# A change to a kernel

A Trainium2 kernel in raw Bass. Each change is traced through the code before it is run; then its result is given, and at the end why.

## The inputs

From the reference program:

~~~python
kernel_name = 'mk_adj_preln_d1_adj_r2_1c3452'
~~~

The reference program's inputs, by name, type and shape:

~~~text
x: float32 [2048, 256]
adj: int32 [2048, 2048]
nodemask: int32 [2048]
L0_gnn_h_target: float32 [2048, 256]
L0_gnn_ln1_scale: float32 [256]
L0_gnn_ln1_bias: float32 [256]
L0_gnn_Wq: float32 [256, 256]
L0_gnn_bq: float32 [256]
L0_gnn_Wk: float32 [256, 256]
L0_gnn_bk: float32 [256]
L0_gnn_Wv: float32 [256, 256]
L0_gnn_bv: float32 [256]
L0_gnn_Wo: float32 [256, 256]
L0_gnn_bo: float32 [256]
L0_gnn_ln2_scale: float32 [256]
L0_gnn_ln2_bias: float32 [256]
L0_gnn_W1: float32 [256, 1024]
L0_gnn_W2: float32 [1024, 256]
~~~

## The kernel

This version passes the check below. Parts that the changes do not touch are left out, as marked.

~~~python
from contextlib import ExitStack
import concourse.bass as bass
from concourse import mybir
F32 = mybir.dt.float32
F32R = mybir.dt.float32r
BF16 = mybir.dt.bfloat16
I32 = mybir.dt.int32
ACT = mybir.ActivationFunctionType
ALU = mybir.AluOpType
AX_X = mybir.AxisListType.X
P = 128
HEADS = 8
HD = 32
# ... lines 14 to 16 left out
CHUNK = 512
TILES = CHUNK // P
RING = 8
SLOTS = 2
RSQRT_GUESS = 0x5F3759DF
NEWTON = 3
def graph_attention(nc, x, adj, nodemask, h_target, ln1_scale, ln1_bias, Wq, bq, Wk, bk, Wv, bv, Wo, bo,
                    ln2_scale, ln2_bias, W1, W2, out):
    S, D = x.shape
    FF = W1.shape[1]
    NCH = S // CHUNK
    ST = S // P
    DC = D // P
    FC = FF // P
    GROUPS = D // P
    PER = P // HD
# ... lines 33 to 35 left out
    AUX = 3 * HD
    KROWS = AUX + 2
    QSCALE = float(HD) ** -0.5
    STACKS = 16 * 3 * PER
    HALF = ST // 2
# ... lines 41 to 43 left out
    TAKEN = [i for i in range(ST) if i not in ADDED]
# ... lines 45 to 48 left out
    x_rows = x.rearrange("(n p) d -> p n d", p=P)
# ... lines 50 to 57 left out
    with ExitStack() as ctx:
        def sb(name, shape, dt, scope=ctx):
            return scope.enter_context(nc.sbuf_tensor(name, shape, dt))
        def sem(name):
            return ctx.enter_context(nc.semaphore(name))
        slot = [ctx.enter_context(nc.psum_tensor(f"slot{i}", [P, 2, CHUNK], F32)) for i in range(SLOTS)]
        acc = ctx.enter_context(nc.psum_tensor("acc", [P, 2, CHUNK], F32))
        side = ctx.enter_context(nc.psum_tensor("side", [P, 2, CHUNK], F32))
        side4 = side[:].rearrange("p a (b c) -> p (a b) c", c=D)
        acc4 = acc[:].rearrange("p a (b c) -> p (a b) c", c=D)
        ident = sb("ident", [P, P], F32)
        zeros = ident[0:2, P - ZROW:P]
        ones = sb("ones", [P, HD], F32)
        headsum = sb("headsum", [P, P], BF16)
        gamma1 = sb("gamma1", [P, DC], F32)
        beta1 = sb("beta1", [P, DC], F32)
        nodes = sb("nodes", [P, ST], F32)
        kbias = sb("kbias", [P, GROUPS], F32)
        qbias = sb("qbias", [P, GROUPS], F32)
# ... lines 77 to 91 left out
        V = sb("V", [P, ST, D], F32, att)
        early = att.enter_context(ExitStack())
        xs = sb("xs", [P, ST, D], F32, early)
        sb("even_halves", [P, 2, ST, CHUNK], BF16, early)
        w_raw = sb("w_raw", [P, 3, DC, D], F32, early)
        wk_hi = sb("wk_hi", [P, DC, D], F32R, early)
        wk_lo = sb("wk_lo", [P, DC, D], F32R, early)
        wv_hi = sb("wv_hi", [P, DC, D], F32R, early)
        wv_lo = sb("wv_lo", [P, DC, D], F32R, early)
        vbias = sb("vbias", [P, D], F32, early)
        qbias_in = sb("qbias_in", [P, GROUPS], F32, early)
        nm_int = sb("nm_int", [P, ST], I32, early)
        early.close()
        qst = sb("qst", [P, 2, HEADS, CHUNK], F32R, att)
        maskT = sb("maskT", [P, 2, ST, CHUNK], BF16, att)
        rows = sb("rows", [P, TILES, D], F32, att)
        with ExitStack() as parts:
            late_hi = sb("late_hi", [P, DC, CHUNK], F32R, parts)
            late_lo = sb("late_lo", [P, DC, CHUNK], F32R, parts)
        proj = sb("proj", [P, GROUPS, CHUNK], F32, att)
        proj_hi = sb("proj_hi", [P, GROUPS, CHUNK], F32, att)
        adj_raw = sb("adj_raw", [P, S], BF16, att)
        evac = sb("evac", [P, CHUNK], F32, att)
        wq_hi = sb("wq_hi", [P, DC, D], F32R, att)
        wq_lo = sb("wq_lo", [P, DC, D], F32R, att)
# ... lines 117 to 124 stand in the diff
            moments_s = sb("moments_s", [P, 2, ST, 2], F32, early2)
            rstd_s = sb("rstd_s", [P, 2, ST, 1], F32, early2)
            shift_s = sb("shift_s", [P, ST, 1], F32, early2)
# ... lines 128 to 133 stand in the diff
        mneg = proj[0:TILES * HEADS, 0, 0:P]
        mrow = proj[0:TILES * HEADS, 1, 0:2 * P].bitcast(F32R).rearrange("p (a t) -> p a t", a=2)
        qcopy = [turned_full, proj_hi[:]]
        att.close()
        ffn = ctx.enter_context(ExitStack())
# ... lines 139 to 145 left out
        ht = sb("ht", [P, TILES, D], F32, ffn)
        gamma1_row = sb("gamma1_row", [P, D], F32, ffn)
        beta1_row = sb("beta1_row", [P, D], F32, ffn)
        obias = sb("obias", [P, D], F32, ffn)
        gamma2 = sb("gamma2", [P, D], F32, ffn)
# ... lines 151 to 170 left out
        w2_hi = sb("w2_hi", [P, FC, D], F32R, ffn)
        w2_lo = sb("w2_lo", [P, FC, D], F32R, ffn)
        sb("odd_mask", [P, ST, CHUNK], BF16, ffn)
        w1_raw = sb("w1_raw", [P, DC, FF], F32, ffn)
        w2_raw = w1_raw[:].rearrange("p c n -> p (c n)").rearrange("p (f d) -> p f d", f=FC)
        wo_raw = sb("wo_raw", [P, DC, D], F32, ffn)
        wo_hi = sb("wo_hi", [P, DC, D], F32R, ffn)
        wo_lo = sb("wo_lo", [P, DC, D], F32R, ffn)
        sums = sb("sums", [P, HEADS * S // P], F32, ffn)
        no_edge = sb("no_edge", [P, HEADS * S // P], F32, ffn)
        params_in = sem("params_in")
        nodes_in = sem("nodes_in")
        consts = sem("consts")
        pool_made = sem("pool_made")
# ... lines 185 to 190 stand in the diff
        x_rest_in = sem("x_rest_in")
        norm_a = sem("norm_a")
        rectified = sem("rectified")
        norm_b = sem("norm_b")
        k_turned = sem("k_turned")
        k_affine = sem("k_affine")
        k_masked = sem("k_masked")
        k_hi = sem("k_hi")
        k_lo = sem("k_lo")
        k_projected = sem("k_projected")
        k_out = sem("k_out")
        k_squared = sem("k_squared")
        k_split_hi = sem("k_split_hi")
        k_split_lo = sem("k_split_lo")
        k_stacked = sem("k_stacked")
        v_projected = sem("v_projected")
        v_ready = sem("v_ready")
        k_norms = sem("k_norms")
        k_norm_max = sem("k_norm_max")
        rows_in = sem("rows_in")
        norm_t = sem("norm_t")
        ht_kept = sem("ht_kept")
        turned = sem("turned")
        affine_out = sem("affine_out")
        hi_ready = sem("hi_ready")
        lo_ready = sem("lo_ready")
        projected = sem("projected")
        proj_out = sem("proj_out")
        squared = sem("squared")
        split_hi = sem("split_hi")
        split_lo = sem("split_lo")
# ... lines 222 to 281 left out
        gate = {n: sem(f"gate_{n}") for n in ("sp", "pool", "dve", "pe")}
        block = ctx.enter_context(nc.Block())
        def three(mm, dst, a_hi, a_lo, b_hi, b_lo, first, last):
            mm(dst, a_hi, b_hi, start=first, stop=False)
            mm(dst, a_hi, b_lo, start=False, stop=False)
            return mm(dst, a_lo, b_hi, start=False, stop=last)
# ... lines 288 to 290 left out
        def layer_stats(dve, src, st, mo, rs, n, signal, base):
# ... lines 292 to 304 left out
            dve.wait_ge(signal, done + 2)
            nc.vector.tensor_scalar(rs.bitcast(I32), rs.bitcast(I32), -1, RSQRT_GUESS, ALU.mult, ALU.add
                                    ).then_inc(signal, 1)
            dve.wait_ge(signal, done + 3)
            for k in range(NEWTON):
                nc.vector.tensor_tensor(ne, rs, rs, ALU.mult).then_inc(signal, 1)
                dve.wait_ge(signal, done + 4 + 3 * k)
                nc.vector.scalar_tensor_tensor(out=ne, in0=va, scalar=-0.5, in1=ne, op0=ALU.mult, op1=ALU.mult
                                               ).then_inc(signal, 1)
                dve.wait_ge(signal, done + 5 + 3 * k)
                nc.vector.scalar_tensor_tensor(out=rs, in0=ne, scalar=1.5, in1=rs, op0=ALU.add, op1=ALU.mult
                                               ).then_inc(signal, 1)
                dve.wait_ge(signal, done + 6 + 3 * k)
        def layer_apply(src, mo, rs, n, signal):
            for t in range(n):
                nc.vector.tensor_scalar(src[:, t, :], src[:, t, :], mo[:, t, 0:1], rs[:, t, :],
                                        ALU.subtract, ALU.mult).then_inc(signal, 1)
# ... lines 322 to 326 left out
        EARLY_COLS = (NCH - 1) * CHUNK
        def packed(saved_sums, part):
            ts = slice(0, EARLY_COLS) if part == 0 else slice(EARLY_COLS, S)
# ... lines 330 to 336 left out
        KBUF = [(proj, proj_hi), (proj_odd, proj_hi_odd)]
# ... lines 338 to 342 left out
        def _(sp):
            def after(semaphore, value):
                sp.wait_ge(semaphore, value)
                sp.sem_inc(gate["sp"], 1)
            def turn_mask(c, t, par):
                after(adj_in, 16 * (c * TILES + t + 1))
                if isinstance(c, int) and c == 0:
                    dst = mask_flat[:, 0:ST, t * P:(t + 1) * P]
                else:
                    dst = mask_flat[:, bass.ds(par * ST, ST), t * P:(t + 1) * P]
                sp.dma_start_transpose(dst, adj_raw[:]).then_inc(mask_turned, 16)
            def keep_rows(src, c):
# ... lines 355 to 364 stand in the diff
                        sp.dma_start(qst_flat[HD * part:HD * part + HD, heads, :].bitcast(F32),
                                     src[HD * j:HD * j + HD, :, :]).then_inc(stacked, 16)
                heads = slice(base, base + HEADS) if isinstance(c, int) else bass.ds(base, HEADS)
                dst = qst_flat[AUX:KROWS, heads, :].bitcast(F32).rearrange("r h t -> r (h t)")
                sp.dma_start(dst.rearrange("r (k z) -> r k z", z=ZROW),
# ... lines 370 to 373 left out
            def find_maximum(c, general):
                with sp.If(general):
                    after(stacked, STACKS * (c + 1))
                    after(norms, c + 1)
                    for k in range(HEADS // 2):
                        if k > 1:
                            after(max_masked, (c * HEADS // 2 + k - 1) * TILES * PAIRS * 2)
# ... lines 381 to 385 left out
                    for t in range(TILES):
                        for part in range(2):
                            sp.dma_start(
                                qst_flat[AUX + part:AUX + part + 1, bass.ds(qpart(c), HEADS),
                                         t * P:(t + 1) * P].bitcast(F32),
                                mrow[t * HEADS:(t + 1) * HEADS, part, :].bitcast(F32)).then_inc(max_stacked, 16)
# ... lines 392 to 395 left out
            def save_context(c, g):
                G = c * GROUPS + g
                after(evacuated, 2 * (G + 1) + 1)
                sp.dma_start(ctx_saved[g * P:(g + 1) * P, cols(c)], evac[:]).then_inc(saved, 16)
                after(evacuated, 2 * (G + 1) + 2)
                sp.dma_start(sums_saved[g * PER:(g + 1) * PER, cols(c)], evac[0:P:HD, :]).then_inc(saved, 16)
            def load_sums(part):
                sp.dma_start(sums[:, places(part)], packed(sums_saved, part)).then_inc(sums_in, 16)
            def store_inverses(part):
                sp.wait_ge(inverted, INV * (part + 1))
                sp.dma_start(packed(inverse_saved, part), sums[:, places(part)]).then_inc(inverses_out, 16)
            def column(v):
# ... lines 408 to 428 stand in the diff
            keep_rows(rows_first, 0)
            stack_queries(0)
            sp.sem_inc(saved, 32)
            sp.wait_ge(flag_ready, 2)
            general = load_flag()
            sp.sem_inc(flag_read, 1)
            find_maximum(0, general)
            def front(c):
                after(norms, c)
                after(max_turned, c)
                sp.dma_start(rows[:], ht_rows[:, of_chunk(c), :]).then_inc(rows_in, 16)
                after(mask_tested, 4 * c)
                after(masked, (c - 1) * UNITS + SLOTS + 1)
                turn_mask(c, 0, c % 2)
                keep_rows(rows, c)
                turn_mask(c, 1, c % 2)
                turn_mask(c, 2, c % 2)
                save_context(c - 1, 0)
                after(scored, (c - 1) * UNITS + 1)
# ... lines 448 to 457 left out
            sp.wait_ge(stacked, STACKS * NCH)
# ... lines 459 to 472 left out
            def load_mix(c):
                for g in range(GROUPS):
                    heads = inverse_saved[g * PER:(g + 1) * PER, cols(c)]
                    sp.dma_start(dT[:, g, :], heads[:, None, :].to_broadcast([PER, HD, CHUNK])).then_inc(mix_in, 16)
# ... lines 477 to 493 left out
            sp.dma_start(xr[:], x_rows[:, 0:TILES, :]).then_inc(x_in, 16)
# ... lines 495 to 503 left out
            def load_x(c):
                after(xy_ready, c)
                sp.dma_start(xr[:], x_rows[:, of_chunk(c), :]).then_inc(x_in, 16)
# ... lines 507 to 519 left out
        def _(pool):
            def after(semaphore, value):
                pool.wait_ge(semaphore, value)
                pool.sem_inc(gate["pool"], 1)
            def load_adj(c, t, first=False):
                if not first:
                    after(mask_turned, 16 * (c * TILES + t))
                pool.dma_start(adj_raw[:], adj_rows[bass.ds(c * TILES + t, 1)].rearrange("o p s -> (o p) s")
                               ).then_inc(adj_in, 16)
            load_adj(0, 0, first=True)
            pool.dma_start(node_row[:], nodemask.rearrange("(o s) -> o s", o=1).to_broadcast([P, S])
                           ).then_inc(nodes_in, 16)
            nc.gpsimd.memset(ident[:], 0.0).then_inc(pool_made, 1)
            nc.gpsimd.memset(ones[:], 1.0).then_inc(pool_made, 1)
            nc.gpsimd.memset(headsum[:], 0.0).then_inc(pool_made, 1)
            pool.wait_ge(pool_made, 3)
            nc.gpsimd.affine_select(out=ident[:], in_=ident[:], compare_op=ALU.not_equal, fill=1.0, base=0,
                                    pattern=[[-1, P]], channel_multiplier=1).then_inc(pool_made, 1)
            for j in range(PER):
                pool.wait_ge(pool_made, 4 + j)
                nc.gpsimd.memset(headsum[HD * j:HD * j + HD, HD * j:HD * j + HD], 1.0).then_inc(pool_made, 1)
            pool.wait_ge(pool_made, 4 + PER)
# ... lines 542 to 566 stand in the diff
            def queries_lo(c):
                pool.wait_ge(squared, c + 1)
                pool.wait_ge(split_hi, c + 1)
                nc.gpsimd.tensor_tensor(proj[:].bitcast(F32R), proj[:], proj_hi[:], ALU.subtract
                                        ).then_inc(split_lo, 1)
            def find_maximum(c, general):
                with pool.If(general):
                    for k in range(HEADS // 2):
                        for t in range(TILES):
                            if k or t:
                                after(max_masked, ((c * HEADS // 2 + k) * TILES + t) * 2 * 2)
                            pool.dma_start(adj_raw[:], adj_rows[bass.ds(c * TILES + t, 1)].rearrange(
                                "o p s -> (o p) s")).then_inc(max_adj_in, 16)
# ... lines 580 to 587 stand in the diff
            pool.sem_inc(flag_read, 1)
            after(mask_turned, 16 * TILES)
            find_maximum(0, general)
            def add_up(c, g, i, pair):
                def at(tile):
                    return probs[:, ((g * ST + tile) * PAIRS + pair) % RING]
                k = c * ADDS + add_index(g, i, pair)
                pool.wait_ge(exped, c * UNITS + (g * ST + i) * PAIRS + pair + 1)
                if i == ADDED[1]:
                    after(closed, c * GROUPS + g + 1)
                    nc.gpsimd.tensor_tensor(psum2[:, pair], at(ADDED[0]), at(i), ALU.add).then_inc(added, 1)
                else:
                    after(added, k - PAIRS + 1 + 1)
                    nc.gpsimd.tensor_tensor(psum2[:, pair], psum2[:, pair], at(i), ALU.add).then_inc(added, 1)
            def chunk(c, last):
                todo = {
                    (0, 1): lambda: load_adj(c + 1, 0), (0, 6): lambda: load_adj(c + 1, 1),
# ... lines 605 to 614 left out
            def weight_lo(k):
                dst, src, hi = ((wo_lo, wo_raw[:], wo_hi), (w1_lo, w1_raw[:], w1_hi), (w2_lo, w2_raw, w2_hi))[k]
                pool.wait_ge(w3_hi, k + 1)
                nc.gpsimd.tensor_tensor(dst[:], src, hi[:].bitcast(F32), ALU.subtract).then_inc(w3_lo, 1)
# ... lines 619 to 636 left out
            def finish_y(c, first=False):
# ... lines 638 to 642 left out
                nc.gpsimd.tensor_tensor(y[:], y[:], beta2[:, None, :].to_broadcast(wide3), ALU.add
# ... lines 644 to 647 left out
                if not first:
# ... lines 649 to 651 left out
                nc.gpsimd.tensor_tensor(xy[:], xr[:], y[:], ALU.add).then_inc(xy_ready, 1)
            nc.gpsimd.tensor_tensor(beta1_row[:], beta1_row[:], obias[:], ALU.add).then_inc(residual, 1)
            pool.wait_ge(residual, 1)
            make_residual(0)
            finish_y(0, first=True)
            with pool.Fori(1, NCH) as c:
                make_residual(c)
# ... lines 659 to 676 stand in the diff
                act.wait_ge(k_projected, c + 1)
                if c >= 2:
                    act.wait_ge(k_stacked, STACKS * (c - 1))
                for g in range(GROUPS):
                    nc.scalar.activation(whole[:, g, :], slot[1][:, g, :], ACT.Identity, bias=kbias[:, g:g + 1]
                                         ).then_inc(k_out, 1)
                act.wait_ge(k_out, GROUPS * (c + 1))
                if c:
                    act.wait_ge(k_norms, c)
                nc.scalar.activation(squares_early, whole[:], ACT.Square).then_inc(k_squared, 1)
# ... lines 687 to 728 stand in the diff
            act.wait_ge(vmean_ready, 1)
            act.sem_inc(evacuated, 2)
            def evacuate(c, g, b):
                G = c * GROUPS + g
                act.wait_ge(closed if b else context_done, G + 2 if b else G + 1)
                act.wait_ge(saved, 16 * (2 * G + b) + 32)
                nc.scalar.copy(evac[:], acc[:, b, :]).then_inc(evacuated, 1)
# ... lines 736 to 740 left out
            def weight_hi(k):
                dst, src = ((wo_hi, wo_raw[:]), (w1_hi, w1_raw[:]), (w2_hi, w2_raw))[k]
                act.wait_ge(w3_in, 32 if k < 2 else 48)
                nc.scalar.copy(dst[:], src).then_inc(w3_hi, 1)
# ... lines 745 to 751 stand in the diff
                    todo[(g + 1) * UG + AHEAD - 2] = lambda g=g: evacuate(c, g, 0)
                    todo[(g + 1) * UG + AHEAD + 1] = lambda g=g: evacuate(c, g, 1)
                for u in range(START, UNITS + START):
                    if u in todo:
# ... lines 756 to 765 left out
            def context_hi(c):
                act.wait_ge(divided, 4 * (c + 1))
                nc.scalar.copy(cT_hi[:], cT[:]).then_inc(c_hi, 1)
            def turned_y(c):
# ... lines 770 to 774 left out
                nc.scalar.copy(yT_hi[:], yT[:]).then_inc(y_hi, 1)
# ... lines 776 to 794 left out
        def _(dve):
            nc.vector.memset(kmax[:], 0.0).then_inc(k_norm_max, 1)
            MADE = 1
            def first_norm(half):
                ts = slice(half * HALF, (half + 1) * HALF)
# ... lines 800 to 802 left out
                nc.vector.scalar_tensor_tensor(out=shift_s[:, ts], in0=moments_s[:, 0, ts, 0:1], scalar=-1.0,
                                               in1=rstd_s[:, 0, ts], op0=ALU.mult, op1=ALU.mult).then_inc(norm_a, 1)
            def second_norm(half):
                ts = slice(half * HALF, (half + 1) * HALF)
                per = stat_steps(HALF) + HALF
                dve.wait_ge(rectified, HALF * (half + 1))
# ... lines 809 to 816 left out
            dve.wait_ge(x_rest_in, 16)
            first_norm(1)
            dve.wait_ge(params_in, 16 * 9)
            dve.wait_ge(nodes_in, 16)
            nc.vector.tensor_scalar(nodes[:], nm_int[:], 1, None, ALU.is_equal).then_inc(k_norm_max, 1)
            nc.vector.tensor_scalar(node_row[:], node_row[:], 1.0, None, ALU.is_equal).then_inc(k_norm_max, 1)
            MADE += 2
            second_norm(0)
            dve.wait_ge(k_norm_max, MADE)
            dve.sem_inc(consts, 1)
            dve.wait_ge(w_hi_ready, 4)
            for i, (dst, hi) in enumerate(((wk_lo, wk_hi), (wv_lo, wv_hi), (wq_lo, wq_hi))):
                nc.vector.tensor_tensor(dst[:], w_raw[:, i], hi[:].bitcast(F32), ALU.subtract).then_inc(w_lo_ready, 1)
            second_norm(1)
            target_norm(rows_first, 0)
            layer_apply(rows_first, moments, rstd, TILES, norm_t)
            def test_mask(c, t):
                dve.wait_ge(mask_turned, 16 * (c * TILES + t + 1))
                if isinstance(c, int) and c == 0:
                    m = mask_flat[:, 0:ST, t * P:(t + 1) * P]
                else:
                    m = mask_flat[:, bass.ds((c % 2) * ST, ST), t * P:(t + 1) * P]
                nc.vector.tensor_scalar(m, m, 0.0, None, ALU.is_equal).then_inc(mask_tested, 1)
            for c in range(NCH):
# ... lines 841 to 852 stand in the diff
                nc.vector.tensor_reduce(nmax[:], side[:], AX_X, ALU.max).then_inc(norm_max, 1)
                dve.wait_ge(norm_max, 2 * c + 1)
                nc.vector.tensor_tensor(nmax[:], nmax[:], kmax[:], ALU.mult).then_inc(norm_max, 1)
                dve.wait_ge(norm_max, 2 * c + 2)
                nc.vector.tensor_reduce(bound[:], nmax[:], AX_X, ALU.max).then_inc(bound_col, 1)
            def decide(c, first=False):
                dve.wait_ge(bound_row, c + 1)
                nc.vector.tensor_reduce(bound1[:], side[0:1, 0, 0:P], AX_X, ALU.max).then_inc(flag_ready, 1)
                dve.wait_ge(flag_ready, 2 * c + 1)
                if not first:
# ... lines 863 to 870 left out
            def find_maximum(c, general):
                with dve.If(general):
                    dve.wait_ge(stacked, STACKS * (c + 1))
                    n = 0
                    for k in range(HEADS // 2):
                        for t in range(TILES):
# ... lines 877 to 880 left out
                            for h in (2 * k, 2 * k + 1):
                                for half in range(2):
# ... lines 883 to 886 left out
                                    nc.vector.scalar_tensor_tensor(
# ... lines 888 to 890 left out
                                        op1=ALU.add).then_inc(max_masked, 1)
# ... lines 892 to 897 left out
                    nc.vector.tensor_reduce(mcol[:], mpart[:], AX_X, ALU.max).then_inc(max_col, 1)
# ... lines 899 to 986 left out
            def gelu_lo(c):
                for f in range(FC):
                    dve.wait_ge(gelu_out, 2 * (c * FC + f + 1))
                    nc.vector.tensor_tensor(g_lo[:, f, :], g_full[:, f % 2, :], g_hi[:, f, :].bitcast(F32),
                                            ALU.subtract).then_inc(g_split, 1)
            def finish(c, first=False):
# ... lines 993 to 996 left out
                for t in range(TILES):
                    node = nodes[:, t:t + 1] if first else nodes[:, bass.ds(c * TILES + t, 1)]
                    nc.vector.scalar_tensor_tensor(out=result[:, t, :], in0=acc4[:, t, :], scalar=node,
                                                   in1=xy[:, t, :], op0=ALU.mult, op1=ALU.add).then_inc(summed, 1)
# ... lines 1001 to 1019 left out
        def _(pe):
            def turn(dst, src, t0, signal):
                for t in range(TILES):
                    for d in range(DC):
                        mm = pe.transpose(dst[:, d, t * P:(t + 1) * P], src[:, t0 + t, d * P:(d + 1) * P], ident[:])
                mm.then_inc(signal, 1)
            def project(dst, w_hi, w_lo, hi, lo, signal, groups):
                for g in groups:
                    for d in range(DC):
                        out_cols = slice(g * P, (g + 1) * P)
                        mm = three(pe.matmul, dst[:, g, :], w_hi[:, d, out_cols], w_lo[:, d, out_cols],
                                   hi[:, d, :], lo[:, d, :], d == 0, d == DC - 1)
                mm.then_inc(signal, 1)
            def take_norms(squares, signal):
                for g in range(GROUPS):
                    mm = pe.matmul(side[:, g, :], headsum[:], squares[:, g, :], start=True, stop=True)
                mm.then_inc(signal, 1)
            def turn_source(c):
                half = c * TILES // HALF
                pe.wait_ge(norm_b, half * (stat_steps(HALF) + HALF) + stat_steps(HALF)
                           + (c + 1) * TILES - half * HALF)
# ... lines 1041 to 1090 stand in the diff
            pe.sem_inc(closed, 1)
            def load_flag(c):
                pe.wait_ge(flag_ready, 2 * c + 2)
                pe.sem_inc(gate["pe"], 1)
# ... lines 1095 to 1097 left out
            def find_maximum(c, general):
                with pe.If(general):
                    n = 0
                    for k in range(HEADS // 2):
                        pe.wait_ge(q_copied[k % 2], 16 * (HEADS // 4 * c + k // 2 + 1))
                        for t in range(TILES):
                            for h in range(2):
                                for half in range(2):
                                    if n:
                                        pe.wait_ge(max_masked, c * TILES * HEADS * 2 + n)
                                    for b in range(2):
                                        s0 = (2 * half + b) * CHUNK
                                        mm = pe.matmul(side[:, b, :], qcopy[k % 2][0:AUX, h, t * P:(t + 1) * P],
                                                       kst[0:AUX, 2 * k + h, s0:s0 + CHUNK].bitcast(F32),
                                                       start=True, stop=True)
                                    mm.then_inc(max_scored, 1)
                                    n += 1
                    pe.wait_ge(max_col, 2 * c + 1)
                    pe.transpose(side[0:TILES * HEADS, 0, 0:P], mcol[:], ident[:]).then_inc(max_turned, 1)
# ... lines 1117 to 1121 left out
            def scores(c, u):
                g, i, pair = u // UG, u % UG // PAIRS, u % PAIRS
                pe.wait_ge(masked, c * UNITS + u + 1)
                for k in range(2):
                    h = g * PER + 2 * pair + k
                    mm = pe.matmul(slot[u % SLOTS][:, k, :], kst[0:KROWS, h, i * P:(i + 1) * P],
                                   qst_flat[0:KROWS, bass.ds(qpart(c) + h, 1), :].rearrange("p o t -> p (o t)"),
                                   start=True, stop=True)
                mm.then_inc(scored, 1)
            def context(c, g, i):
# ... lines 1132 to 1135 left out
                for j in range(PER):
                    h = g * PER + j
                    mm = pe.matmul(acc[HD * j:HD * j + HD, 0, :], V[:, i, h * HD:(h + 1) * HD],
                                   probs[:, (u + j // 2) % RING, j % 2, :], start=(i == 0), stop=(i == ST - 1))
                if i == ST - 1:
                    mm.then_inc(context_done, 1)
                elif i in ADDED:
                    mm.then_inc(used, PAIRS)
            def add_sums(c, g, i):
                u = (g * ST + i) * PAIRS
                first = i == TAKEN[0]
                if first:
                    pe.wait_ge(evacuated, 2 * (c * GROUPS + g) + 2)
                for j in range(PER):
                    mm = pe.matmul(acc[HD * j:HD * j + HD, 1, :], ones[:], probs[:, (u + j // 2) % RING, j % 2, :],
                                   start=first, stop=False)
                mm.then_inc(used, PAIRS)
            def close(c, g):
                pe.wait_ge(added, c * ADDS + (g + 1) * OPS + 1)
                for j in range(PER):
                    mm = pe.matmul(acc[HD * j:HD * j + HD, 1, :], ones[:], psum2[:, j // 2, j % 2, :],
                                   start=False, stop=True)
                mm.then_inc(closed, 1)
            def queries_ready(c):
                pe.wait_ge(stacked, STACKS * (c + 1))
                pe.wait_ge(q_zeroed, 16 * (c + 1))
                pe.wait_ge(max_stacked, 16 * 2 * TILES * (c + 1))
# ... lines 1163 to 1170 stand in the diff
                        todo[u]()
                    if u + AHEAD < UNITS:
                        scores(c, u + AHEAD)
                    elif not last:
                        if u == UNITS - AHEAD:
# ... lines 1176 to 1178 left out
                    if u % PAIRS == 0:
                        context(c, k // ST, k % ST)
                    elif k % ST not in ADDED:
                        add_sums(c, k // ST, k % ST)
                    if u == UG:
                        close(c, 0)
                close(c, GROUPS - 1)
            pe.wait_ge(keys_oned, 1)
            pe.wait_ge(k_stacked, STACKS * NCH)
            queries_ready(0)
            for u in range(AHEAD):
                scores(0, u)
            with pe.Fori(0, NCH - 1) as c:
                chunk(c, False)
            chunk(NCH - 1, True)
            pe.wait_ge(w3_lo, 3)
            def attend(c):
                pe.wait_ge(c_lo, c + 1)
                for t in range(TILES):
                    ts = slice(t * P, (t + 1) * P)
                    for d in range(DC):
                        mm = three(pe.matmul, side4[:, t, :], cT_hi[:, d, ts], cT_lo[:, d, ts],
                                   wo_hi[:, d, :], wo_lo[:, d, :], d == 0, d == DC - 1)
                mm.then_inc(attended, 1)
            def turn_y(c):
                pe.wait_ge(norm_y, (c + 1) * LN_STEPS)
                turn(side, y, 0, y_turned)
            def widen(c, first=False):
                pe.wait_ge(y_lo, c + 1)
                for f in range(FC):
# ... lines 1209 to 1211 left out
                    for d in range(DC):
                        mm = three(pe.matmul, slot[f % 2][:, f // 2 % 2, :], w1_hi[:, d, fs], w1_lo[:, d, fs],
                                   yT_hi[:, d, :], yT_lo[:, d, :], d == 0, d == DC - 1)
                    mm.then_inc(ff1, 1)
            def narrow(c, first=False, last=False):
# ... lines 1217 to 1219 left out
                for t in range(TILES):
                    if t == TILES - 1 and not last:
                        turn_y(c + 1)
                    ts = slice(t * P, (t + 1) * P)
                    for f in range(FC):
                        mm = three(pe.matmul, acc4[:, t, :], g_hi[:, f, ts], g_lo[:, f, ts],
                                   w2_hi[:, f, :], w2_lo[:, f, :], f == 0, f == FC - 1)
                mm.then_inc(ff2, 1)
# ... lines 1228 to 1257 left out
~~~

## The check

Each version is built for the chip and then run in the instruction-level simulator with its race detector on. The run must end, and the outputs must be finite and agree with the reference within bounds. A version can fail by a data race, a semaphore race, a deadlock, NaN or inf, wrong values, a read of memory that it has not written, or a refusal by the build. The simulator fills memory that was never written with NaN and refuses most reads of bytes that still belong to an earlier tile.

## Change 1, to the kernel above

~~~diff
--- before.py
+++ after.py
@@ -117,8 +117,10 @@
         with ExitStack() as early2:
             proj_odd = sb("proj_odd", [P, GROUPS, CHUNK], F32, early2)
             proj_hi_odd = sb("proj_hi_odd", [P, GROUPS, CHUNK], F32, early2)
-            rT_hi = sb("rT_hi", [P, DC, CHUNK], F32R, early2)
-            rT_lo = sb("rT_lo", [P, DC, CHUNK], F32R, early2)
+            RT = [(sb(f"rT_hi{i}", [P, DC, CHUNK], F32R, early2), sb(f"rT_lo{i}", [P, DC, CHUNK], F32R, early2))
+                  for i in range(2)]
+            wide_odd = sb("wide_odd", [P, DC, CHUNK], F32, early2)
+            vsum = sb("vsum", [P, D], F32, early2)
             rows_first = sb("rows_first", [P, TILES, D], F32, early2)
             node_row = sb("node_row", [P, S], BF16, early2)
             stats_s = sb("stats_s", [P, ST, 6], F32, early2)
@@ -128,6 +130,7 @@
         probs = sb("probs", [P, RING, 2, CHUNK], F32, att)
         psum2 = sb("added", [P, PAIRS, 2, CHUNK], F32, att)
         turned_full = rows[:].rearrange("p t d -> p (t d)").rearrange("p (d t) -> p d t", d=DC)
+        WIDE = [turned_full, wide_odd[:]]
         squares_late = turned_full.bitcast(BF16).rearrange("p d t -> p (d t)")[:, 0:GROUPS * CHUNK].rearrange(
             "p (g t) -> p g t", g=GROUPS)
         squares_early = evac[:].bitcast(BF16).rearrange("p (g t) -> p g t", g=GROUPS)
@@ -185,6 +188,7 @@
         keys_oned = sem("keys_oned")
         w_hi_ready = sem("w_hi_ready")
         w_lo_ready = sem("w_lo_ready")
+        vsum_ready = sem("vsum_ready")
         vmean_done = sem("vmean_done")
         vmean_ready = sem("vmean_ready")
         x_rows_in = sem("x_rows_in")
@@ -355,10 +359,12 @@
                 after(norm_t, (c + 1) * LN_STEPS)
                 sp.dma_start(hts_rows[:, of_chunk(c), :], src[:]).then_inc(ht_kept, 16)
             def stack_queries(c):
-                after(split_lo, c + 1)
+                after(split_hi, c + 1)
                 base = HEADS if isinstance(c, int) else sp.snap(qpart(c))
-                for j in range(PER):
-                    for part in range(3):
+                for part in range(3):
+                    if part == 2:
+                        after(split_lo, c + 1)
+                    for j in range(PER):
                         src = proj if part == 2 else proj_hi
                         heads = (slice(base + j, base + HEADS, PER) if isinstance(c, int)
                                  else bass.ds(base + j, GROUPS, PER))
@@ -408,21 +414,25 @@
                 return v.rearrange("(g p) -> p g", p=P)
             sp.dma_start(xs[:, 0:TILES, :], x_rows[:, 0:TILES, :]).then_inc(x_rows_in, 16)
             sp.dma_start(xs[:, TILES:2 * TILES, :], x_rows[:, TILES:2 * TILES, :]).then_inc(x_rows_in, 16)
+            sp.dma_start(xs[:, 2 * TILES:, :], x_rows[:, 2 * TILES:, :]).then_inc(x_rest_in, 16)
             for i, w in enumerate((Wk, Wv, Wq)):
                 sp.dma_start(w_raw[:, i], w.rearrange("(c p) n -> p c n", p=P)).then_inc(params_in, 16)
-            sp.dma_start(xs[:, 2 * TILES:, :], x_rows[:, 2 * TILES:, :]).then_inc(x_rest_in, 16)
             sp.dma_start(vbias[:], row_vector(bv)).then_inc(params_in, 16)
             with nc.allow_non_contiguous_dma(reason="columns of small vectors"):
                 for dst, src in ((kbias, bk), (qbias_in, bq), (gamma1, ln1_scale), (beta1, ln1_bias),
                                  (nm_int, nodemask)):
                     sp.dma_start(dst[:], column(src)).then_inc(params_in, 16)
             sp.dma_start(rows_first[:], ht_rows[:, 0:TILES, :]).then_inc(rows_in, 16)
+            turn_mask(0, 0, 0)
             for c in range(NCH):
-                turn_mask(0, c, 0)
-                sp.wait_ge(k_split_lo, c + 1)
+                if c + 1 < TILES:
+                    turn_mask(0, c + 1, 0)
+                sp.wait_ge(k_split_hi, c + 1)
                 whole, hi = KBUF[c % 2]
-                for j in range(PER):
-                    for part in range(3):
+                for part in (0, 2, 1):
+                    if part == 1:
+                        sp.wait_ge(k_split_lo, c + 1)
+                    for j in range(PER):
                         src = whole if part == 1 else hi
                         sp.dma_start(kst[HD * part:HD * part + HD, j::PER, c * CHUNK:(c + 1) * CHUNK].bitcast(F32),
                                      src[HD * j:HD * j + HD, :, :]).then_inc(k_stacked, 16)
@@ -542,25 +552,18 @@
             nc.gpsimd.memset(kst[AUX:KROWS].bitcast(F32), 1.0).then_inc(keys_oned, 1)
             pool.wait_ge(keys_oned, 1)
             pool.wait_ge(consts, 1)
-            wide = turned_full
             for c in range(NCH):
+                wide, (hi, lo) = WIDE[c % 2], RT[c % 2]
                 pool.wait_ge(k_affine, DC * (c + 1))
                 nc.gpsimd.tensor_tensor(wide, wide, node_row[:, None, c * CHUNK:(c + 1) * CHUNK].to_broadcast(
                     [P, DC, CHUNK]), ALU.mult).then_inc(k_masked, 1)
                 pool.wait_ge(k_hi, c + 1)
-                if c:
-                    pool.wait_ge(v_projected, c)
-                nc.gpsimd.tensor_tensor(rT_lo[:], wide, rT_hi[:].bitcast(F32), ALU.subtract).then_inc(k_lo, 1)
-                if c:
-                    whole, hi = KBUF[(c - 1) % 2]
-                    pool.wait_ge(k_split_hi, c)
-                    nc.gpsimd.tensor_tensor(whole[:].bitcast(F32R), whole[:], hi[:], ALU.subtract
-                                            ).then_inc(k_split_lo, 1)
-                if c + 1 < TILES:
+                if c >= 2:
+                    pool.wait_ge(v_projected, c - 1)
+                nc.gpsimd.tensor_tensor(lo[:], wide, hi[:].bitcast(F32), ALU.subtract).then_inc(k_lo, 1)
+                if c < 2:
                     load_adj(0, c + 1)
-            whole, hi = KBUF[(NCH - 1) % 2]
-            pool.wait_ge(k_split_hi, NCH)
-            nc.gpsimd.tensor_tensor(whole[:].bitcast(F32R), whole[:], hi[:], ALU.subtract).then_inc(k_split_lo, 1)
+            load_adj(0, 3)
             def turned_lo(c, hi, lo):
                 pool.wait_ge(hi_ready, c + 1)
                 nc.gpsimd.tensor_tensor(lo, turned_full, hi.bitcast(F32), ALU.subtract).then_inc(lo_ready, 1)
@@ -580,8 +583,8 @@
                     after(max_masked, (c + 1) * TILES * 2 * HEADS)
                 with pool.Else():
                     pool.sem_inc(max_adj_in, 16 * TILES * HEADS // 2)
-            pool.wait_ge(v_projected, NCH)
-            turned_lo(0, rT_hi[:], rT_lo[:])
+            pool.wait_ge(v_projected, NCH - 1)
+            turned_lo(0, RT[0][0][:], RT[0][1][:])
             queries_lo(0)
             pool.wait_ge(flag_ready, 2)
             general = pool.value_load(flag[0:1, 0:1], min_val=0, max_val=1)
@@ -659,18 +662,19 @@
                 finish_y(c)
         @block.scalar
         def _(act):
-            act.wait_ge(params_in, 16 * 9)
-            nc.scalar.mul(qbias[:], qbias_in[:], QSCALE).then_inc(w_hi_ready, 1)
-            for i, dst in enumerate((wk_hi, wv_hi, wq_hi)):
-                nc.scalar.copy(dst[:], w_raw[:, i]).then_inc(w_hi_ready, 1)
             for half in range(2):
                 act.wait_ge(norm_a, (half + 1) * (stat_steps(HALF) + 1))
                 for t in range(half * HALF, (half + 1) * HALF):
                     nc.scalar.activation(xs[:, t, :], xs[:, t, :], ACT.Relu, bias=shift_s[:, t, :],
                                          scale=rstd_s[:, 0, t, :]).then_inc(rectified, 1)
-            def affine(src, signal):
+                if half == 0:
+                    act.wait_ge(params_in, 16 * 9)
+                    nc.scalar.mul(qbias[:], qbias_in[:], QSCALE).then_inc(w_hi_ready, 1)
+                    for i, dst in enumerate((wk_hi, wv_hi, wq_hi)):
+                        nc.scalar.copy(dst[:], w_raw[:, i]).then_inc(w_hi_ready, 1)
+            def affine(dst, src, signal):
                 for d in range(DC):
-                    nc.scalar.activation(turned_full[:, d, :], src[:, d, :], ACT.Identity, bias=beta1[:, d:d + 1],
+                    nc.scalar.activation(dst[:, d, :], src[:, d, :], ACT.Identity, bias=beta1[:, d:d + 1],
                                          scale=gamma1[:, d:d + 1]).then_inc(signal, 1)
             def source_out(c):
                 whole, hi = KBUF[c % 2]
@@ -687,42 +691,42 @@
                 nc.scalar.copy(hi[:].bitcast(F32R), whole[:]).then_inc(k_split_hi, 1)
             for c in range(NCH):
                 act.wait_ge(k_turned, c + 1)
-                if c:
-                    act.wait_ge(k_lo, c)
-                affine(slot[0], k_affine)
+                if c >= 2:
+                    act.wait_ge(k_lo, c - 1)
+                affine(WIDE[c % 2], slot[0], k_affine)
                 if c:
                     source_out(c - 1)
                 act.wait_ge(k_masked, c + 1)
-                if c:
-                    act.wait_ge(v_projected, c)
-                nc.scalar.copy(rT_hi[:], turned_full).then_inc(k_hi, 1)
-            source_out(NCH - 1)
-            def queries_affine(c, hi, first=False):
+                if c >= 2:
+                    act.wait_ge(v_projected, c - 1)
+                nc.scalar.copy(RT[c % 2][0][:], WIDE[c % 2]).then_inc(k_hi, 1)
+            def queries_affine(c, src, hi, first=False):
                 act.wait_ge(turned, c + 1)
                 if first:
-                    act.wait_ge(k_lo, NCH)
-                    act.wait_ge(v_projected, NCH)
+                    act.wait_ge(k_lo, NCH - 1)
+                    act.wait_ge(v_projected, NCH - 1)
                 else:
                     act.wait_ge(ht_kept, 16 * (c + 1))
                     act.wait_ge(stacked, STACKS * c)
                     act.wait_ge(max_stacked, 16 * 2 * TILES * c)
-                affine(side, affine_out)
+                affine(turned_full, src, affine_out)
                 act.wait_ge(affine_out, DC * (c + 1))
                 nc.scalar.copy(hi, turned_full).then_inc(hi_ready, 1)
-            def queries_out(c, first=False):
+            def queries_out(c, src, first=False):
                 act.wait_ge(projected, GROUPS * (c + 1))
                 if first:
                     act.wait_ge(k_stacked, STACKS * NCH)
                 for g in range(GROUPS):
-                    nc.scalar.activation(proj[:, g, :], side[:, g, :], ACT.Identity, bias=qbias[:, g:g + 1],
+                    nc.scalar.activation(proj[:, g, :], src[:, g, :], ACT.Identity, bias=qbias[:, g:g + 1],
                                          scale=QSCALE).then_inc(proj_out, 1)
             def queries_split(c):
                 act.wait_ge(proj_out, GROUPS * (c + 1))
                 act.wait_ge(lo_ready, c + 1)
                 nc.scalar.activation(squares_late, proj[:], ACT.Square).then_inc(squared, 1)
                 nc.scalar.copy(proj_hi[:].bitcast(F32R), proj[:]).then_inc(split_hi, 1)
-            queries_affine(0, rT_hi[:], first=True)
-            queries_out(0, first=True)
+            queries_affine(0, slot[0], RT[0][0][:], first=True)
+            source_out(NCH - 1)
+            queries_out(0, slot[0], first=True)
             queries_split(0)
             act.wait_ge(vmean_done, 1)
             nc.scalar.mul(vmean[:], acc[:, 0, 0:GROUPS], 1.0 / S).then_inc(vmean_ready, 1)
@@ -745,7 +749,7 @@
             def chunk(c, last):
                 n = c + 1
                 todo = {
-                    17: lambda: queries_affine(n, late_hi[:]), 33: lambda: queries_out(n), 34: lambda: queries_split(n)}
+                    17: lambda: queries_affine(n, side, late_hi[:]), 33: lambda: queries_out(n, side), 34: lambda: queries_split(n)}
                 if last:
                     todo = {10: lambda: weight_hi(0), 16: lambda: weight_hi(1), 50: lambda: weight_hi(2)}
                 for g in range(GROUPS):
@@ -841,12 +845,18 @@
                 dve.wait_ge(v_projected, c + 1)
                 nc.vector.tensor_tensor(V[:, c * TILES:(c + 1) * TILES, :], acc4,
                                         vbias[:, None, :].to_broadcast([P, TILES, D]), ALU.add).then_inc(v_ready, 1)
+                whole, hi = KBUF[c % 2]
+                dve.wait_ge(k_squared, c + 1)
+                dve.wait_ge(k_split_hi, c + 1)
+                nc.vector.tensor_tensor(whole[:].bitcast(F32R), whole[:], hi[:], ALU.subtract).then_inc(k_split_lo, 1)
                 dve.wait_ge(k_norms, c + 1)
                 dve.wait_ge(k_norm_max, MADE + 2 * c)
                 nc.vector.tensor_reduce(nmax[:], side[:], AX_X, ALU.max).then_inc(k_norm_max, 1)
                 dve.wait_ge(k_norm_max, MADE + 2 * c + 1)
                 nc.vector.tensor_tensor(kmax[:], kmax[:], nmax[:], ALU.max).then_inc(k_norm_max, 1)
                 test_mask(0, c)
+            dve.wait_ge(v_ready, NCH)
+            nc.vector.tensor_reduce(vsum[:], V[:].rearrange("p i d -> p d i"), AX_X, ALU.add).then_inc(vsum_ready, 1)
             dve.wait_ge(k_norm_max, MADE + 2 * NCH)
             def target_bound(c):
                 dve.wait_ge(norms, c + 1)
@@ -1041,50 +1051,52 @@
                 if c:
                     pe.wait_ge(k_affine, DC * c)
                 turn(slot[0], xs, c * TILES, k_turned)
-            pe.wait_ge(pool_made, 4 + PER)
-            turn_source(0)
-            pe.wait_ge(w_lo_ready, 3)
-            for c in range(NCH):
-                if c + 1 < NCH:
-                    turn_source(c + 1)
-                pe.wait_ge(k_lo, c + 1)
-                if c:
-                    pe.wait_ge(k_out, GROUPS * c)
-                project(slot[1], wk_hi, wk_lo, rT_hi, rT_lo, k_projected, range(GROUPS))
-                if c:
-                    pe.wait_ge(v_ready, c)
-                for t in range(TILES):
-                    for d in range(DC):
-                        ts = slice(t * P, (t + 1) * P)
-                        mm = three(pe.matmul, acc4[:, t, :], rT_hi[:, d, ts], rT_lo[:, d, ts],
-                                   wv_hi[:, d, :], wv_lo[:, d, :], d == 0, d == DC - 1)
-                mm.then_inc(v_projected, 1)
-                pe.wait_ge(k_squared, c + 1)
-                if c:
-                    pe.wait_ge(k_norm_max, 3 + 2 * c - 1)
-                take_norms(squares_early, k_norms)
-            def turn_target(c, src):
+            def turn_target(c, src, dst):
                 pe.wait_ge(norm_t, (c + 1) * LN_STEPS)
-                turn(side, src, 0, turned)
-            def project_target(c, hi, lo, g):
+                turn(dst, src, 0, turned)
+            def project_target(c, hi, lo, dst, g):
                 pe.wait_ge(lo_ready, c + 1)
-                project(side, wq_hi, wq_lo, hi, lo, projected, [g])
+                project(dst, wq_hi, wq_lo, hi, lo, projected, [g])
             def target_norms(c):
                 pe.wait_ge(squared, c + 1)
                 take_norms(squares_late, norms)
             def bound_to_row(c):
                 pe.wait_ge(bound_col, c + 1)
                 pe.transpose(side[0:1, 0, 0:P], bound[:], ident[:]).then_inc(bound_row, 1)
+            pe.wait_ge(pool_made, 4 + PER)
+            turn_source(0)
+            pe.wait_ge(w_lo_ready, 3)
+            for c in range(NCH):
+                hi, lo = RT[c % 2]
+                if c + 1 < NCH:
+                    turn_source(c + 1)
+                else:
+                    pe.wait_ge(k_affine, DC * NCH)
+                    turn_target(0, rows_first, slot[0])
+                pe.wait_ge(k_lo, c + 1)
+                if c:
+                    pe.wait_ge(k_out, GROUPS * c)
+                project(slot[1], wk_hi, wk_lo, hi, lo, k_projected, range(GROUPS))
+                if c:
+                    pe.wait_ge(v_ready, c)
+                for t in range(TILES):
+                    for d in range(DC):
+                        ts = slice(t * P, (t + 1) * P)
+                        mm = three(pe.matmul, acc4[:, t, :], hi[:, d, ts], lo[:, d, ts],
+                                   wv_hi[:, d, :], wv_lo[:, d, :], d == 0, d == DC - 1)
+                mm.then_inc(v_projected, 1)
+                if c + 1 == NCH:
+                    for g in range(GROUPS):
+                        project_target(0, *RT[0], slot[0], g)
+                pe.wait_ge(k_squared, c + 1)
+                if c:
+                    pe.wait_ge(k_norm_max, 3 + 2 * c - 1)
+                take_norms(squares_early, k_norms)
             pe.wait_ge(k_norm_max, 3 + 2 * NCH - 1)
-            turn_target(0, rows_first)
+            target_norms(0)
+            pe.wait_ge(vsum_ready, 1)
             for g in range(GROUPS):
-                project_target(0, rT_hi, rT_lo, g)
-            target_norms(0)
-            pe.wait_ge(v_ready, NCH)
-            for g in range(GROUPS):
-                for i in range(ST):
-                    mm = pe.matmul(acc[:, 0, g:g + 1], V[:, i, g * P:(g + 1) * P], ones[:, 0:1],
-                                   start=(i == 0), stop=(i == ST - 1))
+                mm = pe.matmul(acc[:, 0, g:g + 1], vsum[:, g * P:(g + 1) * P], ones[:, 0:1], start=True, stop=True)
             mm.then_inc(vmean_done, 1)
             bound_to_row(0)
             pe.sem_inc(used, RING)
@@ -1163,8 +1175,8 @@
             def chunk(c, last):
                 n = c + 1
                 todo = {} if last else {
-                    14: lambda: turn_target(n, rows), 25: lambda: project_target(n, late_hi, late_lo, 0),
-                    27: lambda: project_target(n, late_hi, late_lo, 1), 37: lambda: target_norms(n),
+                    14: lambda: turn_target(n, rows, side), 25: lambda: project_target(n, late_hi, late_lo, side, 0),
+                    27: lambda: project_target(n, late_hi, late_lo, side, 1), 37: lambda: target_norms(n),
                     41: lambda: bound_to_row(n), UNITS - AHEAD: lambda: find_maximum(n, load_flag(n))}
                 for u in range(UNITS):
                     if u in todo:
~~~

### Trace

1. The hunks in order.
- SBUF: `RT` becomes two hi/lo pairs, and `wide_odd` and `vsum` are added in `early2`. `WIDE` pairs `turned_full` with `wide_odd`. Semaphore `vsum_ready` is new.
- SP: `stack_queries` waits `split_hi`, then `split_lo` before part 2. The x load is reordered. `turn_mask` runs one tile ahead. Key stacking goes in parts (0,2,1).
- Pool: double-buffered lo, key lo split removed, adjacency loads moved, and the query wait is `v_projected` NCH-1.
- ACT: weight copies come after the first Relu half. Waits lag by two. `queries_affine(0)` precedes `source_out(NCH-1)`, reading `slot[0]`.
- DVE: takes the key lo split and a `vsum` reduce.
- PE: chunk 0's target turn and projection move into trip 3 on `slot[0]`. The V mean uses `vsum`.

2. Sizes. The `kbias`, `qbias_in` and `beta1` loads use DC=2 columns, and the other constants fit S=2048, D=256: NCH=4, ST=16, DC=GROUPS=2, PER=4, STACKS=192. Does `early2` grow past what follows it? Per partition: 8192 (odd pair) + 16384 (RT) + 4096 (`wide_odd`) + 1024 (`vsum`) + 4096 (`rows_first`) + 4096 (`node_row`) + 384+256+128+64 = 38720 bytes. `probs` plus `psum2` need 32768+8192 = 40960 at the same start. The high-water mark is unchanged, so space holds.

3. Aliasing now differs: RT covers ring slots 2-5, `wide_odd` slot 6, `vsum` and most of `rows_first` slot 7. The tail of `rows_first`, `node_row` and the statistics lie under `psum2`. A first write to a probs slot follows unit scores, and PE issues `scores(0,0)` after all its RT, `vsum` and `rows_first` reads. PE's `k_lo` 4 wait covers Pool's and ACT's last `wide_odd` uses. The store of `rows_first` (`ht_kept`) is the other reader. It formerly overlapped slot 4, written earlier in the ring. The wait guarding that write is in lines left out. A guard before unit 4 in program order also precedes unit 7. `psum2` waits `exped`.

4. Double buffering. ACT c=0,1: first use, no wait. c=2: `k_lo` 1 means Pool finished WIDE[0] and RT[0] hi of chunk 0; `v_projected` 1 means PE finished RT[0]. c=3: `k_lo` 2, `v_projected` 2, the odd pair. Pool lo c=2 waits `v_projected` 1. Each reuse is matched by the right count.

5. Adjacency circulation, a possible cycle. Pool: load 0; trip 0 load 1 after `mask_turned` 16; trip 1 load 2 after 32; after the loop load 3 after 48. SP: turn 0; trip 0 turn 1; trip 1 turn 2; trip 2 turn 3, needing `adj_in` 64, hence Pool's whole loop through `k_lo` 4. SP therefore holds back chunk 2's key stack. Who needs that stack before `k_lo` 4? ACT trip 3 runs `source_out(2)`, waiting `k_stacked` 192, chunk 0 only. `source_out(3)` wants 384, chunks 0 and 1, issued before the block. DVE `test_mask(0,2)` needs 48, from SP trip 1. SP trip 1 needs `k_split_lo` 1, from DVE trip 0, which needs `v_projected` 1 and ACT's `source_out(0)`. No cycle there.

6. PE trip 3. `k_affine` 8 frees `slot[0]`. `turn_target` needs `norm_t`, made by DVE before its chunk loop. Then `k_lo` 4, `k_out` 6 (`source_out(2)`), `k_projected` 4, `v_ready` 3, `v_projected` 4, then `lo_ready` 1. Pool reaches `turned_lo` after load 3 and `v_projected` 3, then `hi_ready` 1. ACT gives that from `queries_affine(0)`, waiting `turned` 1, `k_lo` 3, `v_projected` 3, all earlier. Would placing `source_out(3)` after it starve anyone? PE waits `k_squared` 4 only after `project_target`, and Pool needs nothing from it. ACT's `source_out(3)` needs `k_projected` 4 and `k_norms` 3, both issued already. Flow continues.

7. Do Pool's RT[0] writes race PE? `v_projected` 3 covers chunk 2, the last source chunk on RT[0], since PE matmuls complete in program order; trip 3's source projections read RT[1]. `turned_full` is freed by `k_lo` 3.

8. `slot[0]` banks: PE turn, ACT affine read after `turned`, PE projection after `lo_ready` (which follows `hi_ready` and `affine_out`), ACT `queries_out` after `projected` 2. The next writer is `scores(0,0)` after `queries_ready`: `stacked` 192 follows `split_hi`, which follows `proj_out`. Both banks are handed over properly.

9. DVE key split: `wait k_squared c+1` and `k_split_hi c+1` precede the in-place write of `whole`, so both ACT reads are done. SP's parts 0 and 2 read `hi`; part 1 waits `k_split_lo`. Trip 3: DVE's split precedes its `k_norms` 4 wait, so `k_stacked` can reach 768 and `queries_out(0)` opens. The DVE operands are SBUF with the same partition start, as the PSUM and quadrant rules want.

10. `stack_queries`: parts 0 and 1 read `proj_hi`, final at `split_hi`; part 2 reads `proj` after `split_lo`. The count stays 12 transfers, 192. Could an earlier start clobber `qst`? Chunk c's `split_hi` is on ACT after 34 units of chunk c-1, past the scores of c-2. Chunk 0 uses the second half, over `even_halves`, unread.

11. ACT start: DVE's `first_norm` halves need only x loads. `second_norm(0)` needs `rectified` 8, then `w_hi_ready` 4, which ACT gives right after half 0. `params_in` totals 3+1+5 = 9 transfers. ACT takes half 1 next. No circle, and `beta1`, `gamma1`, `kbias` are loaded before use.

12. Mean of V: DVE waits `v_ready` 4, reduces `p d i` over i into [128,256], written before PE's `vsum_ready` 1. A matmul with `ones[:, 0:1]` sums partitions into `acc[:,0,g]`. The same total results, each column with `start=True` and no accumulation to lose. `acc` was last read by the V add, covered by that wait.

13. `side`: `k_norm_max` 10 precedes `target_norms(0)`; DVE trip 3's reduce brings 3+6+1 = 10. `norms` then lets the bound be taken before `bound_to_row`. Moved names and argument orders (`project_target(0, *RT[0], slot[0], g)`) match their definitions, and later chunks pass `side` as before.

14. Weighing: no fault was found. The riskiest new access is PE projecting queries from RT[0] into `slot[0]` inside trip 3, closed by `pe.wait_ge(lo_ready, c + 1)` and Pool's `v_projected` NCH-1 wait. Residual doubt sits in the unseen guard for the shifted `rows_first`. The forecast is that the check passes.

Verdict before the run: it passes the check (chance of passing: 83 in 100).

### Result

The version failed with a semaphore race.

~~~text
SemaphoreRace: Activation (I-1475) waits for semaphore $125 k_stacked >= 192, which can be met by SP (I-72) (incremented it to 16), SP (I-73) (incremented it to 32), SP (I-74) (incremented it to 48), SP (I-75) (incremented it to 64), SP (I-76) (incremented it to 80), SP (I-77) (incremented it to 96), SP (I-78) (incremented it to 112), SP (I-79) (incremented it to 128), SP (I-81) (incremented it to 144), SP (I-82) (incremented it to 160), SP (I-83) (incremented it to 176), SP (I-84) (incremented it to 192) and also by SP (I-89) (incremented it to 208), SP (I-90) (incremented it to 224), SP (I-91) (incremented it to 240), SP (I-92) (incremented it to 256), SP (I-93) (incremented it to 272), SP (I-94) (incremented it to 288), SP (I-95) (incremented it to 304), SP (I-96) (incremented it to 320), SP (I-98) (incremented it to 336), SP (I-99) (incremented it to 352), SP (I-100) (incremented it 
~~~

## Trying a fix

Activation's `k_stacked >= 192` is `STACKS * (c - 1)` in `source_out(2)`. It means chunk 0's twelve transfers, SP I-72 to I-84, yet chunk 1's, from I-89, may count towards it; the message is cut there. They wait for `k_split_hi` 2, from `source_out(1)`, before Activation's wait, and nothing makes them follow chunk 0's completions. The old order likely did: `turn_mask(0, 1)` followed chunk 0's stack on SP's queue, and `k_split_lo` 2 followed Pool's wait for `mask_turned` 32. The hoisted turns and the early `k_split_hi` start broke that. The wait for 384 in `source_out(3)` has the same slip with chunk 2, released by `source_out(2)`. Each chunk's stack must follow the previous chunk's full count; one SP wait covers both and keeps the hoisted turns.

~~~diff
--- before.py
+++ after.py
@@ -428,4 +428,6 @@
                 if c + 1 < TILES:
                     turn_mask(0, c + 1, 0)
+                if c:
+                    sp.wait_ge(k_stacked, STACKS * c)
                 sp.wait_ge(k_split_hi, c + 1)
                 whole, hi = KBUF[c % 2]
~~~

SP's waits for 192, 384 and 576 put every later `k_stacked` increment after those that Activation's waits count. They need only transfers SP has already released, so no cycle arises: chunk 0's part 1 needs `k_split_lo` 1, which DVE gives without SP's next trip. No count or size changes. The remaining risk is a second fault hidden by this one, such as the unseen guard on the moved `rows_first`; a pass is likelier. Chance of passing: 80 in 100.

The patched version passed the check.

The pass confirms that SP's waits for `k_stacked` remove the race at 192 and any that it hid (the patched version was not run on a chip). The patch cures the fault: a chunk's stack now starts after the previous one has landed. It gives up the overlap of neighbouring stacks. The wait for 576 was not tested alone and looks spare: `k_split_hi` 4 already follows Activation's wait for 384. The try's "Each chunk's stack must follow the previous chunk's full count" was therefore too strict for chunk 3.

## Why change 1 failed

The rule: an increment that a wait does not count is safe when it is ordered after the wait or after the increments that the wait counts. The Trainium skill's page "DMA: Bandwidth & Descriptors" warns that a later transfer's early completions can fill a shared count. Before the change the hand-over through the mask turns likely gave the second order. On a chip, ACT could overwrite `proj` or `proj_hi` while a transfer still reads it (not run).

The trace in hindsight. Step 5 went wrong: "ACT trip 3 runs `source_out(2)`, waiting `k_stacked` 192, chunk 0 only". The count was taken as naming its producers, and "`source_out(3)` wants 384, chunks 0 and 1" repeats the error. The step tested only whether each count could be reached, not who else could increment before the wait was met. Step 4 checked buffer reuse only for `k_lo` and `v_projected`, and step 9 treated `k_stacked` as a total.

Step 1 had listed two moves that mattered, `turn_mask` one tile ahead and the key lo split leaving Pool. It left out a third: SP now starts each key stack at `k_split_hi` instead of `k_split_lo`. No step asked what order the old arrangement had carried. There, turn 1 stood behind chunk 0's stack on SP's queue, and Pool waited for that turn before it released chunk 1's stack. That this kept the two stacks' increments in order is likely, since it rests on how completions on one queue follow each other, which no run tested alone.

To carry over. When a change lets DMAs of a later chunk issue earlier on a semaphore that counts several chunks, check for each intermediate wait that the later chunk's increments are ordered after it, or after the increments that it counts. A correct intermediate count does not by itself show which transfers have completed.
